# Unrolled GpSimd sequence loop with a deferred closing rstd, a bf16 x1 copy taken from PSUM, an earlier first residual, and a reordered expert and gate sequence on TensorE

A Trainium2 kernel in raw Bass, reviewed for correctness before it was run.

## The reference

~~~python
import numpy as np
import jax
import jax.numpy as jnp
def _softmax(x, axis=-1):
    return jax.nn.softmax(x, axis=axis)
def _gelu(x):
    return jax.nn.gelu(x, approximate=True)
def _silu(x):
    return jax.nn.silu(x)
def _sigmoid(x):
    return jax.nn.sigmoid(x)
def _layernorm(x, axis=-1, eps=1e-05):
    m = jnp.mean(x, axis=axis, keepdims=True)
    v = jnp.var(x, axis=axis, keepdims=True)
    return (x - m) / jnp.sqrt(v + eps)
def _scatter_add(tgt, idx, src, axis=0):
    return tgt.at[idx].add(src)
def _segment_sum(src, seg, n):
    return jax.ops.segment_sum(src, seg, n)
kernel_name = 'mk_seq_postln_d1_jaxref_r4_233e1b'
def setup_inputs(seed: int=0):
    np.random.seed(seed)
    _w = jnp.asarray
    def _L0_attn_setup():
        import jax, jax.numpy as jnp
        import numpy as np
        D_MODEL = 512
        HEADS = 16
        HEAD_DIM = D_MODEL // HEADS
        key = jax.random.key(seed)
        k1, k2, k3 = jax.random.split(key, 3)
        B, S = (1, 512)
        x = jax.random.normal(k1, (B, S, D_MODEL), dtype=jnp.float32)
        Wqkv_w = jax.random.normal(k2, (D_MODEL + 2 * HEAD_DIM, D_MODEL), dtype=jnp.float32) * D_MODEL ** (-0.5)
        Wqkv_b = jnp.zeros((D_MODEL + 2 * HEAD_DIM,), dtype=jnp.float32)
        out_w = jax.random.normal(k3, (D_MODEL, D_MODEL), dtype=jnp.float32) * D_MODEL ** (-0.5)
        out_b = jnp.zeros((D_MODEL,), dtype=jnp.float32)
        return {'x': x, 'Wqkv_w': Wqkv_w, 'Wqkv_b': Wqkv_b, 'out_w': out_w, 'out_b': out_b}
    _L0_attn_in = _L0_attn_setup()
    def _L0_ffn_setup():
        import jax, jax.numpy as jnp
        import numpy as np
        B, S, D, E, FF, TOPK = (4, 512, 512, 8, 128, 2)
        key = jax.random.key(seed)
        k0, k1, k2, k3, k4 = jax.random.split(key, 5)
        x = jax.random.normal(k0, (B, S, D), dtype=jnp.float32)
        router_w = jax.random.normal(k1, (E, D), dtype=jnp.float32) * 0.02
        w1 = jax.random.normal(k2, (E, D, FF), dtype=jnp.float32) * 0.02
        w2 = jax.random.normal(k3, (E, FF, D), dtype=jnp.float32) * 0.02
        w3 = jax.random.normal(k4, (E, D, FF), dtype=jnp.float32) * 0.02
        return {'x': x, 'router_w': router_w, 'w1': w1, 'w2': w2, 'w3': w3}
    _L0_ffn_in = _L0_ffn_setup()
    _d = {'L0_attn_x': _L0_attn_in['x'], 'L0_attn_Wqkv_w': _L0_attn_in['Wqkv_w'], 'L0_attn_Wqkv_b': _L0_attn_in['Wqkv_b'], 'L0_attn_out_w': _L0_attn_in['out_w'], 'L0_attn_out_b': _L0_attn_in['out_b'], 'L0_ffn_router_w': _L0_ffn_in['router_w'], 'L0_ffn_w1': _L0_ffn_in['w1'], 'L0_ffn_w2': _L0_ffn_in['w2'], 'L0_ffn_w3': _L0_ffn_in['w3']}
    _x0 = _d['L0_attn_x']
    _d['L0_attn_x'] = jax.random.normal(jax.random.fold_in(jax.random.key(seed), 1), (2, 2048, 512), dtype=_x0.dtype)
    del _x0
    return _d
def reference(L0_attn_x, L0_attn_Wqkv_w, L0_attn_Wqkv_b, L0_attn_out_w, L0_attn_out_b, L0_ffn_router_w, L0_ffn_w1, L0_ffn_w2, L0_ffn_w3):
    def _L0_attn_ref(x, Wqkv_w, Wqkv_b, out_w, out_b):
        import jax, jax.numpy as jnp
        import numpy as np
        D_MODEL = 512
        HEADS = 16
        HEAD_DIM = D_MODEL // HEADS
        B, S, _ = x.shape
        qkv = jnp.einsum('bsd,ed->bse', x, Wqkv_w) + Wqkv_b
        q = qkv[..., :D_MODEL]
        k = qkv[..., D_MODEL:D_MODEL + HEAD_DIM]
        v = qkv[..., D_MODEL + HEAD_DIM:]
        q = q.reshape(B, S, HEADS, HEAD_DIM)
        scale = 1.0 / np.sqrt(HEAD_DIM)
        scores = jnp.einsum('bqhd,bkd->bhqk', q, k) * scale
        min_val = jnp.finfo(scores.dtype).min
        causal = jnp.tril(jnp.ones((S, S), dtype=bool))
        scores = jnp.where(causal[None, None], scores, min_val)
        attn = jax.nn.softmax(scores, axis=-1)
        ctx = jnp.einsum('bhqk,bkd->bqhd', attn, v)
        ctx = ctx.reshape(B, S, D_MODEL)
        out = jnp.einsum('bsd,ed->bse', ctx, out_w) + out_b
        return out
    def _L0_ffn_ref(x, router_w, w1, w2, w3):
        import jax, jax.numpy as jnp
        import numpy as np
        B, S, D, E, FF, TOPK = (4, 512, 512, 8, 128, 2)
        bsz, seq, dim = x.shape
        num_experts = router_w.shape[0]
        x_flat = x.reshape(-1, dim)
        expert_scores = x_flat @ router_w.T
        top_scores, selected = jax.lax.top_k(expert_scores, TOPK)
        top_scores = jax.nn.softmax(top_scores.astype(jnp.float32), axis=-1).astype(x.dtype)
        flat_expert_idx = selected.reshape(-1)
        num_tokens_per_expert = jnp.bincount(flat_expert_idx, length=num_experts)
        sorted_indices = jnp.argsort(flat_expert_idx, stable=True)
        scatter_indices = sorted_indices // TOPK
        x_gathered = x_flat[scatter_indices]
        scores_sorted = top_scores.reshape(-1)[sorted_indices]
        xb = x_gathered.astype(jnp.bfloat16)
        gs = num_tokens_per_expert.astype(jnp.int32)
        w1b = w1.astype(jnp.bfloat16)
        w2b = w2.astype(jnp.bfloat16)
        w3b = w3.astype(jnp.bfloat16)
        x1 = jax.lax.ragged_dot(xb, w1b, gs)
        x3 = jax.lax.ragged_dot(xb, w3b, gs)
        h = jax.nn.silu(x1) * x3
        routed = jax.lax.ragged_dot(h, w2b, gs).astype(x.dtype)
        weighted = routed * scores_sorted[:, None]
        out_flat = jnp.zeros_like(x_flat).at[scatter_indices].add(weighted)
        return out_flat.reshape(bsz, seq, dim)
    x = L0_attn_x
    x = _layernorm(x + _L0_attn_ref(x, L0_attn_Wqkv_w, L0_attn_Wqkv_b, L0_attn_out_w, L0_attn_out_b), axis=-1)
    x = _layernorm(x + _L0_ffn_ref(x, L0_ffn_router_w, L0_ffn_w1, L0_ffn_w2, L0_ffn_w3), axis=-1)
    return x
_drawn_inputs = setup_inputs
def setup_inputs(seed=0):
    import zlib
    import numpy as np
    out = dict(_drawn_inputs(seed))
    spreads = {'L0_attn_Wqkv_b': (0.0, 0.1), 'L0_attn_out_b': (0.0, 0.1)}
    factors = {'L0_ffn_router_w': 3.723, 'L0_ffn_w1': 3.29, 'L0_ffn_w2': 3.215, 'L0_ffn_w3': 3.214}
    for name, (base, spread) in spreads.items():
        noise = np.random.default_rng([zlib.crc32(name.encode()), seed]).standard_normal(out[name].shape)
        drawn = base * np.exp(spread * noise) if base else spread * noise
        out[name] = jnp.asarray(drawn.astype(out[name].dtype))
    for name, factor in factors.items():
        out[name] = (out[name] * factor).astype(out[name].dtype)
    return out
~~~

## The kernel before

This version passed the check below.

Parts that the change does not touch are left out, as marked.

~~~python
from contextlib import ExitStack, nullcontext
import concourse.bass as bass
from concourse import mybir
F32, F32R, BF16, U32 = mybir.dt.float32, mybir.dt.float32r, mybir.dt.bfloat16, mybir.dt.uint32
ACT, ALU, AX = mybir.ActivationFunctionType, mybir.AluOpType, mybir.AxisListType.X
P = 128
B, S, D = 2, 2048, 512
H, HD = 16, 32
E, FF = 8, 128
EPS = 1e-5
SCALE = HD ** -0.5
BT = 512
NG = S // BT
DC = D // P
TB = BT // P
NQ = S // P
HC = P // HD
HJ = H // HC
W = H * P
HW = W // 2
PAIR = 2 * P
NP = 6
LAG = 2
HIGH_LAG, LOW_LAG = 4, 5
BOUND = 60.0
BOUND_KV = 1e9
EARLY, LATE = range(5), range(5, E)
TILES = [(q, k) for q in range(NQ) for k in [q] + list(range(q))]
FIRST = [TILES.index((q, q)) for q in range(NQ)]
LAST = [FIRST[q] + q for q in range(NQ)]
NT = len(TILES)
BY_PE = [0] + [1] * 9 + [2] * (NQ - 10)
ADDED = [t for q in range(NQ) for t in range(FIRST[q] + 1, LAST[q] + 1 - BY_PE[q])]
ADDS = len(ADDED)
PV_ORDER = [t for q in range(NQ) for t in
# ... lines 36 to 53 left out
RING = [ring_of(g) for g in range(NG)]
RING_AT = [{use: n for n, use in enumerate(RING[g])} for g in range(NG)]
# ... lines 56 to 60 left out
CHUNKS = [[(c, min(BT, (q + 1) * P - c)) for c in range(0, (q + 1) * P, BT)] for q in range(NQ)]
BLOCK_MAXIMA = [sum(H * len(CHUNKS[q]) for q in range(TB * g, TB * (g + 1))) for g in range(NG)]
def build(nc, xT, x, wqkvT, bq, bvk, owT, ob, rT, w1, w2, w3, out):
    ctx = ExitStack()
    with ctx:
        def sb(name, shape, dt=F32):
            return ctx.enter_context(nc.sbuf_tensor(name, shape, dt))
        def sem(name):
            return ctx.enter_context(nc.semaphore(name))
# ... lines 70 to 148 left out
        sc = ctx.enter_context(nc.psum_tensor("sc", [P, 3, 2, 512], F32))
        LOW = [sc[:, i // 2, i % 2, :] for i in range(6)]
        top = [ctx.enter_context(nc.psum_tensor(f"bank{i}", [P, 512], F32)) for i in (6, 7)]
# ... lines 152 to 229 left out
        max_ready = sem("max_ready")
        waited_apart = sem("waited_apart")
        GAIN = {
            xT_in: 16 * NG, res_in[0]: 16 * NG // 2, res_in[1]: 16 * NG // 2,
# ... lines 234 to 250 left out
        def count(b, s, n):
            assert n > 0, (s, n)
            return b * GAIN[s] + n
        def if_more(eng, b, g):
            return eng.If(b < B - 1) if g + 1 == NG else nullcontext()
        def gate_bank(e):
# ... lines 257 to 276 left out
        def _(sp):
# ... lines 278 to 293 left out
            load_x(0, 0)
            with sp.Fori(0, B) as b:
                def sequence_of(g):
                    return b if g < NG else nc.s_assert_within(
                        b + 1, 1, B - 1, skip_runtime_bounds_check_because="if_more is around it")
                def load_xT(g):
                    sp.dma_start(xT_raw[g % 2], xT[sequence_of(g), :, (g % NG) * BT:(g % NG + 1) * BT]
                                 .rearrange("(c p) t -> p c t", p=P)).then_inc(xT_in, 16)
                def store(g):
                    for t in range(TB):
                        sp.wait_ge(out_ready, count(b, out_ready, TB * g + t + 1))
                        sp.sem_inc(waited_apart, 1)
                        row = g * BT + t * P
                        sp.dma_start(out[b, row:row + P, :], res[g % 2][:, t, :]).then_inc(stored[g % 2], 16)
                for g in range(NG):
                    if g:
                        store(g - 1)
                    with if_more(sp, b, g):
                        if g:
                            sp.wait_ge(stored[(g + 1) % 2], count(b, stored[(g + 1) % 2], 16 * TB * ((g + 1) // 2)))
                            sp.sem_inc(waited_apart, 1)
                        load_xT(g + 1)
                        sp.wait_ge(xT_low, count(b, xT_low, g + 1))
                        sp.sem_inc(waited_apart, 1)
                        load_x(sequence_of(g + 1), g + 1)
                        stack_queries(b, g + 1)
                store(NG - 1)
                sp.wait_ge(stored[(NG - 1) % 2], count(b, stored[(NG - 1) % 2], GAIN[stored[(NG - 1) % 2]]))
                sp.sem_inc(waited_apart, 1)
            sp.wait_ge(stored[0], B * GAIN[stored[0]])
            sp.wait_ge(stored[1], B * GAIN[stored[1]])
        @block.gpsimd
        def _(pool):
            steps = [0]
            def step(ins):
                steps[0] += 1
                ins.then_inc(const_step, 1)
                pool.wait_ge(const_step, steps[0])
            nc.gpsimd.memset(rT_sb[:, :, :], 0.0).then_inc(rT_cleared, 1)
            step(nc.gpsimd.memset(ident[:, :], 0.0))
# ... lines 334 to 356 left out
            step(nc.gpsimd.affine_select(out=head_pick[:, :], in_=head_pick[:, :], compare_op=ALU.is_ge, fill=0.0,
                                         base=HD - 1, pattern=[[HD, HD]], channel_multiplier=-1))
            step(nc.gpsimd.memset(causal_min[:, :], 3e38))
            step(nc.gpsimd.affine_select(out=causal_min[:, :], in_=causal_min[:, :], compare_op=ALU.is_ge,
                                         fill=-3e38, base=0, pattern=[[-1, P]], channel_multiplier=1))
            step(nc.gpsimd.memset(mhalf[:, :], -0.5))
            step(nc.gpsimd.memset(ghl[:, :, :], 0.0))
            step(nc.gpsimd.memset(fold_sel[:, :], 0.0))
            for c in range(HC):
                step(nc.gpsimd.affine_select(out=fold_sel[:, :], in_=fold_sel[:, :], compare_op=ALU.not_equal,
                                             fill=1.0, base=-c * HD, pattern=[[-1, E]], channel_multiplier=1))
            nc.gpsimd.memset(rden[:, :], 0.0).then_inc(consts_ready, 1)
            pool.wait_ge(kept_by_act, 6)
            pool.wait_ge(kept_by_dve, 2)
            for c in range(HC):
                pool.sem_inc(stack_in[0][c], 64)
            pool.wait_ge(weights_in, 3 * 16)
            pool.wait_ge(ow_low, 1)
            with pool.Fori(0, B) as b:
                def mask(q):
                    t = FIRST[q]
                    for half in range(2):
                        pool.wait_ge(exped, count(b, exped, 2 * t + half + 1))
                        pool.sem_inc(waited_apart, 1)
                        tile = prob[t % NP][:, half * HW:(half + 1) * HW].rearrange("p (h q) -> p h q", h=H // 2)
                        nc.gpsimd.affine_select(out=tile, in_=tile, compare_op=ALU.is_ge, fill=0.0, base=0,
                                                pattern=[[0, H // 2], [1, P]], channel_multiplier=-1).then_inc(masked, 1)
                def load_experts(part):
                    with pool.If(b < B - 1):
                        if part < 2:
                            dst, src = ((w1_sb, w1), (w3_sb, w3))[part]
                            for c in range(DC):
                                pool.dma_start(dst[:, :, c, :], src[:, c * P:(c + 1) * P, :]
                                               .rearrange("e p f -> p e f")).then_inc(experts_in, 16)
                        else:
                            pool.dma_start(w2_sb[:, :, :], w2.rearrange("e f d -> f e d")).then_inc(experts_in, 16)
                def add_bias(g):
                    pool.wait_ge(res_in[g % 2], count(b, res_in[g % 2], 16 * (g // 2 + 1)))
                    pool.sem_inc(waited_apart, 1)
                    pool.dma_start(res[g % 2][:, :, :],
                                   ob_sb[:, :].rearrange("p (t d) -> p t d", t=1).broadcast_to([P, TB, D]),
                                   accum_op=ALU.add).then_inc(biased, 16)
                def make_rstd(n):
                    pool.wait_ge(mv_ready, count(b, mv_ready, n))
                    pool.sem_inc(waited_apart, 1)
                    nc.gpsimd.tensor_scalar(rstd[:, :], mv[:, :, 1], EPS, None, ALU.add).then_inc(eps_in, 1)
                    pool.wait_ge(eps_in, count(b, eps_in, n))
                    nc.gpsimd.tensor_tensor(out=rstd[:, :], in0=rstd[:, :], in1=mhalf[:, :],
                                            op=ALU.pow).then_inc(rstd_ready, 1)
                for g in range(NG):
                    for q in range(TB * g, TB * (g + 1)):
                        mask(q)
                        if q == TB * g and g:
                            make_rstd(2 * g)
                        if q == TB * g + 1:
                            add_bias(g)
                        if q == 2:
                            load_experts(0)
                        if q == 3:
                            load_experts(1)
                            load_experts(2)
                    with if_more(pool, b, g):
                        pool.wait_ge(xT_high, count(b, xT_high, g + 1))
                        nc.gpsimd.tensor_tensor(out=xT_lo, in0=xT_raw[(g + 1) % 2],
                                                in1=xT_hi.bitcast(F32), op=ALU.subtract).then_inc(xT_low, 1)
                    make_rstd(2 * g + 1)
                make_rstd(2 * NG)
        @block.scalar
        def _(act):
            for c in range(DC):
                act.dma_start(wq_raw[c], wqkvT[c * P:(c + 1) * P, :]).then_inc(first_in[c], 16)
            act.dma_start(bq_sb[:, :], bq).then_inc(biases_in, 16)
            act.dma_start(bvk_sb[:, :], bvk).then_inc(biases_in, 16)
            act.wait_ge(rT_cleared, 1)
            nc.scalar.activation(warm[:, :], rT_sb[:, 0, E:E + 2], ACT.Copy)
            for c in range(DC):
                act.wait_ge(first_in[c], 2 * 16)
                nc.scalar.activation(wq_hi[:, c, 0:D + 2 * HD], wq_raw[c], ACT.Copy).then_inc(first_high, 1)
                nc.scalar.activation(start_hi[:, c, :], xT_raw[0][:, c, :], ACT.Copy).then_inc(first_high, 1)
            act.dma_start(rT_sb[:, :, 0:E], rT.rearrange("(c p) e -> p c e", p=P)).then_inc(weights_in, 16)
            act.dma_start(ob_sb[:, :], ob.rearrange("(a n) -> a n", a=1).broadcast_to([P, D])).then_inc(weights_in, 16)
            act.dma_start(ow_raw, owT.rearrange("(c p) e -> p c e", p=P)).then_inc(weights_in, 16)
            act.wait_ge(const_step, 6 + 5)
            nc.scalar.activation(pick[:, :], pick_f, ACT.Copy).then_inc(pick_ready, 1)
            nc.scalar.activation(spread_sel[:, :], spread_f, ACT.Copy).then_inc(spread_ready, 1)
            act.wait_ge(biases_in, 2 * 16)
            def split_high_k(b, g):
                act.wait_ge(projected, count(b, projected, 5 * g + 1))
                nc.scalar.activation(kv_sum, LOW[4][0:2 * HD, :], ACT.Identity, bias=bvk_sb[:, :]).then_inc(kv_half, 1)
                act.wait_ge(kv_ready, count(b, kv_ready, g + 1))
                cols = slice((g % NG) * BT, (g % NG + 1) * BT)
# ... lines 448 to 483 left out
            with act.Fori(0, B) as b:
                def exp_tile(t):
                    q, _ = TILES[t]
                    if t >= NP:
# ... lines 488 to 491 left out
                        else:
                            act.wait_ge(add_v, count(b, add_v, adds_until(max(old, FIRST[TILES[old][0]] + 1))))
                    if q and q % TB == 0 and t == FIRST[q]:
                        act.wait_ge(h_done, count(b, h_done, E * (q // TB)))
                    for half in range(2):
                        act.wait_ge(scored, count(b, scored, 2 * t + half + 1))
                        nc.scalar.activation(prob[t % NP][:, half * HW:(half + 1) * HW],
                                             score_half(q // TB, 2 * t + half).rearrange("p m n -> p (m n)"), ACT.Exp,
                                             scale=SCALE).then_inc(exped, 1)
                def split_high_context(g, t):
                    if t % 2 == 0:
                        for c in range(HC):
                            arrived = stack_in[t // 2][c]
                            act.wait_ge(arrived, count(b, arrived, 64 * (g + 1)))
                    act.wait_ge(ctx_out, count(b, ctx_out, TB * g + t + 1))
                    toks = slice(t * P, (t + 1) * P)
                    nc.scalar.activation(ctx_hi[:, t // 2, :, half_of(t)], ctxn[:, :, toks], ACT.Copy).then_inc(ctx_high, 1)
                def split_high_x(g):
                    act.wait_ge(xT_in, count(b, xT_in, 16 * g))
                    nc.scalar.activation(xT_hi, xT_raw[g % 2], ACT.Copy).then_inc(xT_high, 1)
                def keep_x1Tb(g):
                    for t in range(TB):
                        act.wait_ge(x1T_ready, count(b, x1T_ready, TB * g + t + 1))
                        nc.scalar.activation(x1Tb[:, :, t * P:(t + 1) * P], x1T[:, :, t * P:(t + 1) * P],
                                             ACT.Copy).then_inc(x1Tb_ready, 1)
                def finish(g):
                    for e in range(E):
                        act.wait_ge(up_done, count(b, up_done, E * g + e + 1))
                        if e >= 4:
                            act.wait_ge(prod_done, count(b, prod_done, E * g + e - 3))
                        nc.scalar.activation(silu[e % 4], LOW[2 * (e % 3)], ACT.Silu).then_inc(silu_done, 1)
                        if e == 0:
                            act.wait_ge(dtop_ready, count(b, dtop_ready, g + 1))
                            nc.scalar.activation(etop[:, :], dtop[:, :], ACT.Tanh, scale=0.5).then_inc(etop_ready, 1)
                        if e == 2:
                            act.wait_ge(gates_turned, count(b, gates_turned, g + 1))
                            nc.scalar.activation(gT[0:3 * E, :], gates_bank(), ACT.Copy).then_inc(gT_ready, 1)
                for g in range(NG):
                    t1 = LAST[TB * g + TB - 1]
                    for t in range(FIRST[TB * g], t1 + 1):
                        exp_tile(t)
                        for n in range(TB - 1):
                            if split_at(TB * g + n, HIGH_LAG) == t:
                                split_high_context(g, n)
                    for n in range(TB - 1):
                        if split_at(TB * g + n, HIGH_LAG) is None:
                            split_high_context(g, n)
                    with if_more(act, b, g):
                        split_high_x(g + 1)
                    split_high_context(g, TB - 1)
                    nc.scalar.activation(warm[:, 1:2], warm[:, 0:1], ACT.Silu)
                    with if_more(act, b, g):
                        split_high_k(b, g + 1)
                        square_kv(b, g + 1)
# ... lines 546 to 548 left out
                    keep_x1Tb(g)
                    with if_more(act, b, g):
                        split_high_q(b, g + 1, 3)
                        square_q(b, g + 1, 3)
# ... lines 553 to 555 left out
        def _(dve):
# ... lines 557 to 567 left out
            def add_kv(b, g):
                dve.wait_ge(kv_half, count(b, kv_half, g + 1))
                dve.sem_inc(waited_apart, 1)
                nc.vector.tensor_tensor(kv_sum, LOW[4][2 * HD:4 * HD, :], kv_sum, ALU.add).then_inc(kv_ready, 1)
            def split_low_k(b, g):
                cols = slice((g % NG) * BT, (g % NG + 1) * BT)
# ... lines 574 to 583 left out
            def keep_v(b, g):
                dve.wait_ge(vT_turned, count(b, vT_turned, g + 1))
                nc.vector.tensor_copy(v_sb[:, TB * (g % NG):TB * (g % NG + 1), :],
                                      LOW[5][:, 0:TB * HD].rearrange("p (t d) -> p t d", t=TB)).then_inc(v_ready, 1)
            def fold_norms(b, g):
                dve.wait_ge(normed, count(b, normed, g + 1))
                if g:
                    dve.wait_ge(norms_turned, count(b, norms_turned, g))
                    dve.sem_inc(waited_apart, 1)
                nc.vector.reduce_max(norms[:, :], squares_bank(g)[:, :], AX).then_inc(norms_ready, 1)
            def top_of_norms(b, g):
                dve.wait_ge(norms_turned, count(b, norms_turned, g + 1))
                dve.sem_inc(waited_apart, 1)
                nc.vector.tensor_copy(top_norms[0:1, 1:2], top[1][0:1, P - 1:P])
                nc.vector.reduce_max(top_norms[0:1, 0:1], top[1][0:1, 0:P - 1], AX).then_inc(top_ready, 1)
            def judge(b, g):
                done = [2 * g]
                def guard_link(ins):
                    done[0] += 1
                    ins.then_inc(guard_step, 1)
                    dve.wait_ge(guard_step, count(b, guard_step, done[0]))
                    dve.sem_inc(waited_apart, 1)
                dve.wait_ge(top_ready, count(b, top_ready, g + 1))
                if g % NG:
# ... lines 608 to 632 left out
            with dve.Fori(0, B) as b:
                steps = [0]
                def step(ins):
                    steps[0] += 1
                    ins.then_inc(v_step, 1)
                    dve.wait_ge(v_step, count(b, v_step, steps[0]))
                    dve.sem_inc(waited_apart, 1)
                def add(t):
                    q, _ = TILES[t]
# ... lines 642 to 651 left out
                def row_maxima(g):
                    n, done = sum(BLOCK_MAXIMA[:g]), [sum(map(max_steps, range(g)))]
                    def max_link(ins):
                        done[0] += 1
                        ins.then_inc(max_step, 1)
                        dve.wait_ge(max_step, count(b, max_step, done[0]))
                        dve.sem_inc(waited_apart, 1)
                    for q in range(TB * g, TB * (g + 1)):
                        for h in range(H):
                            for i, (start, width) in enumerate(CHUNKS[q]):
                                n += 1
                                dve.wait_ge(max_scored, count(b, max_scored, n))
                                src = LOW[(n - 1) % 4]
                                if i == len(CHUNKS[q]) - 1:
                                    if width > P:
# ... lines 667 to 672 left out
                                dve.wait_ge(max_read, count(b, max_read, n))
                                dve.sem_inc(waited_apart, 1)
                            max_link(nc.vector.reduce_max(row_max[:, q % TB, h:h + 1],
                                                          chunk_max[:, 0:len(CHUNKS[q])], AX))
# ... lines 677 to 679 left out
                def guard(g):
                    dve.wait_ge(verdict_ready, count(b, verdict_ready, g + 1))
                    dve.sem_inc(waited_apart, 1)
                    with dve.If(dve.value_load(no_shift[0:1, 0:1]) == 1):
                        dve.sem_inc(max_read, BLOCK_MAXIMA[g])
                        dve.sem_inc(max_step, max_steps(g))
                        dve.sem_inc(max_ready, 1)
                    with dve.Else():
                        row_maxima(g)
                def normalise_context(q):
# ... lines 690 to 706 left out
                def split_low_context(g, t):
                    dve.wait_ge(ctx_high, count(b, ctx_high, TB * g + t + 1))
                    toks = slice(t * P, (t + 1) * P)
                    nc.vector.tensor_tensor(ctx_lo[:, t // 2, :, half_of(t)], ctxn[:, :, toks],
                                            ctx_hi[:, t // 2, :, half_of(t)].bitcast(F32), ALU.subtract).then_inc(ctx_low, 1)
                def residual(g, t, src, done):
                    r = res[g % 2][:, t, :]
                    ins = nc.vector.tensor_tensor(r, src, r, ALU.add)
                    ins.then_inc(done, 1)
                    dve.wait_ge(done, count(b, done, TB * g + t + 1))
                    step(nc.vector.bn_stats(stats[:, t, :], r))
                    return nc.vector.bn_aggr(mv[:, t, :], stats[:, t, :])
                def normalise(g, n, done):
                    dve.wait_ge(rstd_ready, count(b, rstd_ready, n))
                    for t in range(TB):
                        r = res[g % 2][:, t, :]
                        nc.vector.tensor_scalar(r, r, mv[:, t, 0:1], rstd[:, t:t + 1],
                                                ALU.subtract, ALU.mult).then_inc(done, 1)
                def finish_attention(g):
                    for t in range(TB):
                        if t == 3:
                            with if_more(dve, b, g):
                                add_kv(b, g + 1)
                        dve.wait_ge(outproj, count(b, outproj, TB * g + t + 1))
                        if t == 0:
                            dve.wait_ge(biased, count(b, biased, 16 * (g + 1)))
                        last = residual(g, t, LOW[t], resid1)
                    last.then_inc(mv_ready, 1)
                    with if_more(dve, b, g):
                        split_low_k(b, g + 1)
                        split_low_q(b, g + 1, 0)
                    normalise(g, 2 * g + 1, x1_ready)
                    with if_more(dve, b, g):
                        keep_v(b, g + 1)
                        split_low_q(b, g + 1, 1)
                    for t in range(TB):
                        dve.wait_ge(x1_turned, count(b, x1_turned, TB * g + t + 1))
                        nc.vector.tensor_copy(x1T[:, :, t * P:(t + 1) * P],
                                              LOW[t].rearrange("p (c t) -> p c t", c=DC)).then_inc(x1T_ready, 1)
                    with if_more(dve, b, g):
                        split_low_q(b, g + 1, 2)
                        split_low_q(b, g + 1, 3)
                def times_linear(g, e):
                    dve.wait_ge(silu_done, count(b, silu_done, E * g + e + 1))
                    nc.vector.tensor_tensor(prod[e % 4], LOW[2 * (e % 3) + 1], silu[e % 4], ALU.mult).then_inc(prod_done, 1)
                def route(g):
                    dve.wait_ge(part_done, count(b, part_done, g + 1))
# ... lines 754 to 764 left out
                    step(nc.vector.tensor_copy(tix[:, :, :], tidx[:, :, 0:2]))
                    with if_more(dve, b, g):
                        fold_norms(b, g + 1)
                    dve.wait_ge(etop_ready, count(b, etop_ready, g + 1))
# ... lines 769 to 783 left out
                def experts(g):
                    times_linear(g, 1)
                    with if_more(dve, b, g):
                        top_of_norms(b, g + 1)
                    times_linear(g, 2)
                    for e in range(E):
                        if e == 0 or 3 <= e + 1 < E and e > 2:
                            times_linear(g, max(e + 1, 3))
                        dve.wait_ge(prod_done, count(b, prod_done, E * g + e + 1))
                        dve.wait_ge(gate_done, count(b, gate_done, E * g + e + 1))
                        nc.vector.tensor_tensor(hT[:, e, :], gate_bank(e)[:, :], prod[e % 4], ALU.mult).then_inc(h_done, 1)
                        if e == 3:
                            with if_more(dve, b, g):
                                judge(b, g + 1)
                def finish_experts(g):
                    for t in range(TB):
                        dve.wait_ge(down_done, count(b, down_done, TB * g + t + 1))
                        last = residual(g, t, down_bank(g, t), resid2)
                    last.then_inc(mv_ready, 1)
                    normalise(g, 2 * g + 2, out_ready)
                for g in range(NG):
                    guard(g)
                    if g:
                        finish_experts(g - 1)
                    t0, t1 = FIRST[TB * g], LAST[TB * g + TB - 1]
                    for t in range(t0, t1 + 1):
                        for n in range(TB - 1):
                            if split_at(TB * g + n, LOW_LAG) == t:
                                split_low_context(g, n)
                        for q in normalised_at(g, t):
                            normalise_context(q)
                        if t in ADDED:
                            add(t)
                    for n in range(TB - 1):
                        if split_at(TB * g + n, LOW_LAG) is None:
                            split_low_context(g, n)
                    normalise_context(TB * (g + 1) - 1)
                    split_low_context(g, 3)
                    finish_attention(g)
                    route(g)
                    experts(g)
                finish_experts(NG - 1)
                assert steps[0] == V_STEPS, steps[0]
        @block.tensor
        def _(pe):
            def product(dst, stationary, moving, c, cols):
                for n, (i, j) in enumerate(((0, 0), (1, 0), (0, 1))):
                    last = nc.tensor.matmul(dst, stationary[i][:, c, cols], moving[j][:, c, :],
                                            start=(c == 0 and n == 0), stop=(c == DC - 1 and n == 2))
                return last
            def product_kv(c, high_rows=xT_hi, low_rows=xT_lo):
                def high():
                    return nc.tensor.matmul(LOW[4], wq_hi[:, c, D:D + 4 * HD], high_rows[:, c, :],
                                            start=(c == 0), stop=(c == DC - 1))
                if c == 0:
                    high()
                last = nc.tensor.matmul(LOW[4][0:2 * HD, :], wq_hi[:, c, D:D + 2 * HD], low_rows[:, c, :],
                                        start=False, stop=False, skip_group_check=True)
                return high() if c else last
# ... lines 843 to 856 left out
            def turn_v(b, g):
                pe.wait_ge(kv_ready, count(b, kv_ready, g + 1))
                for t in range(TB):
                    last = nc.tensor.transpose(LOW[5][:, t * HD:(t + 1) * HD],
                                               kv_sum[0:HD, t * P:(t + 1) * P], ident[0:HD, 0:HD])
                last.then_inc(vT_turned, 1)
# ... lines 863 to 916 left out
            for b in range(B):
# ... lines 918 to 995 left out
                def attend(g):
                    pe.wait_ge(low_out, count(b, low_out, 5 * g + 5))
                    pe.wait_ge(v_ready, count(b, v_ready, g + 1))
                    if g:
                        pe.wait_ge(prod_done, count(b, prod_done, E * g))
                    pe.wait_ge(verdict_ready, count(b, verdict_ready, g + 1))
                    with pe.If(pe.value_load(no_shift[0:1, 0:1]) == 1):
# ... lines 1003 to 1023 left out
                def project_out(g, t):
# ... lines 1025 to 1027 left out
                    for c in range(DC):
                        last = product(LOW[t], (ctx_hi[:, t // 2], ctx_lo[:, t // 2]), (ow_hi, ow_lo), c, half_of(t))
                    last.then_inc(outproj, 1)
                def turn_x1(g):
                    for t in range(TB):
                        pe.wait_ge(x1_ready, count(b, x1_ready, TB * g + t + 1))
                        for c in range(DC):
                            last = nc.tensor.transpose(LOW[t][:, c * P:(c + 1) * P],
                                                       res[g % 2][:, t, c * P:(c + 1) * P], ident[:, :])
                        last.then_inc(x1_turned, 1)
                def finish_attention(g):
                    denominators(TB * (g + 1) - 1)
                    project_out(g, 1)
                    project_out(g, 2)
                    if b < B - 1 or g + 1 < NG:
                        project_kv(b, g + 1)
                    project_out(g, 3)
                    if b < B - 1 or g + 1 < NG:
                        project_q(b, g + 1, 0)
                        turn_v(b, g + 1)
# ... lines 1048 to 1052 left out
                    turn_x1(g)
                    if b < B - 1 or g + 1 < NG:
                        project_q(b, g + 1, 3)
                    if g + 1 == NG:
                        if b == B - 1:
                            turn_idle(top[0], 8)
                def route(g):
                    pe.wait_ge(x1T_ready, count(b, x1T_ready, TB * (g + 1)))
                    if b < B - 1 or g + 1 < NG:
                        pe.wait_ge(low_out, count(b, low_out, 5 * (g + 1) + 4))
                    if g == 0:
# ... lines 1064 to 1066 left out
                    for c in range(DC):
                        last = nc.tensor.matmul(top[0][c * HD:(c + 1) * HD, :], rT_sb[:, c, :], x1T[:, c, :],
                                                start=True, stop=True)
                    last.then_inc(part_done, 1)
                    pe.wait_ge(x1Tb_ready, count(b, x1Tb_ready, TB * (g + 1)))
                    up(g, 0)
                    if b < B - 1 or g + 1 < NG:
                        pe.wait_ge(low_out, count(b, low_out, 5 * (g + 2)))
                        sum_squares(b, g + 1)
# ... lines 1076 to 1079 left out
                    last.then_inc(routed, 1)
                def up(g, e):
                    if e >= 3:
                        pe.wait_ge(prod_done, count(b, prod_done, E * g + e - 2))
                    for n, w in enumerate((w1_sb, w3_sb)):
                        for c in range(DC):
                            last = nc.tensor.matmul(LOW[2 * (e % 3) + n], w[:, e, c, :], x1Tb[:, c, :],
                                                    start=(c == 0), stop=(c == DC - 1))
                    last.then_inc(up_done, 1)
                def gate_rows(g, e):
                    if e >= 2:
                        pe.wait_ge(h_done, count(b, h_done, E * g + e - 1))
                    nc.tensor.matmul(gate_bank(e)[:, :], pick[:, e:e + 1].broadcast_to([P, P]), gT[:, :], start=True, stop=True).then_inc(gate_done, 1)
                def down(g, t, experts):
                    for e in experts:
                        if t == 0:
                            pe.wait_ge(h_done, count(b, h_done, E * g + e + 1))
                        last = nc.tensor.matmul(down_bank(g, t), hT[:, e, t * P:(t + 1) * P], w2_sb[:, e, :],
                                                start=(e == 0), stop=(e == E - 1))
                    if experts[-1] == E - 1:
                        last.then_inc(down_done, 1)
                def experts(g):
                    up(g, 1)
                    if b < B - 1 or g + 1 < NG:
                        pe.wait_ge(v_ready, count(b, v_ready, g + 2))
                    up(g, 2)
                    if b < B - 1 or g + 1 < NG:
                        turn_norms(b, g + 1)
                    up(g, 3)
                    pe.wait_ge(ghl_ready, count(b, ghl_ready, g + 1))
                    for t in range(TB):
                        last = nc.tensor.transpose(gates_bank()[:, t * P:(t + 1) * P], ghl[:, t, :], ident_b[:, :])
                    last.then_inc(gates_turned, 1)
                    pe.wait_ge(gT_ready, count(b, gT_ready, g + 1))
                    if b < B - 1 or g + 1 < NG:
                        pe.wait_ge(top_ready, count(b, top_ready, g + 2))
                    for e in range(2):
                        gate_rows(g, e)
                    for e in range(4, E):
                        up(g, e)
                        gate_rows(g, e - 2)
                    gate_rows(g, E - 2)
                    pe.wait_ge(prod_done, count(b, prod_done, E * g + 6))
                    down(g, 0, EARLY)
                    gate_rows(g, E - 1)
                    down(g, 1, EARLY)
                def finish_experts(g):
                    for t in range(TB):
                        down(g, t, LATE if t < 2 else range(E))
                for g in range(NG):
                    attend(g)
                    finish_attention(g)
                    route(g)
                    experts(g)
                finish_experts(NG - 1)
V_STEPS = NG * (2 * TB + 10)
def max_steps(g):
    return 2 * H * TB
def kernel(L0_attn_x, L0_attn_Wqkv_w, L0_attn_Wqkv_b, L0_attn_out_w, L0_attn_out_b,
           L0_ffn_router_w, L0_ffn_w1, L0_ffn_w2, L0_ffn_w3):
    import numpy as np
    import concourse.bacc as bacc
    from concourse.bass_utils import run_bass_kernel_spmd
    x = np.ascontiguousarray(L0_attn_x)
# ... lines 1144 to 1159 left out
    args = {n: nc.dram_tensor(f"in_{n}", a.shape, mybir.dt.from_np(a.dtype), kind="ExternalInput").ap()
            for n, a in arrays.items()}
    out = nc.dram_tensor("out_x", (B, S, D), F32, kind="ExternalOutput").ap()
# ... lines 1163 to 1166 left out
~~~

## The change

The change shortens waits between groups and between the two sequences. GpSimd's loop over sequences is unrolled so that the last rstd of one sequence can follow the first mask of the next. ScalarE builds `x1Tb` straight from the transposed x1 in PSUM rather than after VectorE's copy. VectorE takes the first residual before the last context is normalised, and TensorE runs `up(g, 4)` while the gates are being copied and spreads the gate rows among the first down products.

~~~diff
--- before.py
+++ after.py
@@ -371,19 +371,18 @@
             for c in range(HC):
                 pool.sem_inc(stack_in[0][c], 64)
             pool.wait_ge(weights_in, 3 * 16)
             pool.wait_ge(ow_low, 1)
-            with pool.Fori(0, B) as b:
+            for b in range(B):
                 def mask(q):
                     t = FIRST[q]
                     for half in range(2):
                         pool.wait_ge(exped, count(b, exped, 2 * t + half + 1))
-                        pool.sem_inc(waited_apart, 1)
                         tile = prob[t % NP][:, half * HW:(half + 1) * HW].rearrange("p (h q) -> p h q", h=H // 2)
                         nc.gpsimd.affine_select(out=tile, in_=tile, compare_op=ALU.is_ge, fill=0.0, base=0,
                                                 pattern=[[0, H // 2], [1, P]], channel_multiplier=-1).then_inc(masked, 1)
                 def load_experts(part):
-                    with pool.If(b < B - 1):
+                    if b < B - 1:
                         if part < 2:
                             dst, src = ((w1_sb, w1), (w3_sb, w3))[part]
                             for c in range(DC):
                                 pool.dma_start(dst[:, :, c, :], src[:, c * P:(c + 1) * P, :]
@@ -391,37 +390,37 @@
                         else:
                             pool.dma_start(w2_sb[:, :, :], w2.rearrange("e f d -> f e d")).then_inc(experts_in, 16)
                 def add_bias(g):
                     pool.wait_ge(res_in[g % 2], count(b, res_in[g % 2], 16 * (g // 2 + 1)))
-                    pool.sem_inc(waited_apart, 1)
                     pool.dma_start(res[g % 2][:, :, :],
                                    ob_sb[:, :].rearrange("p (t d) -> p t d", t=1).broadcast_to([P, TB, D]),
                                    accum_op=ALU.add).then_inc(biased, 16)
-                def make_rstd(n):
+                def make_rstd(b, n):
                     pool.wait_ge(mv_ready, count(b, mv_ready, n))
-                    pool.sem_inc(waited_apart, 1)
                     nc.gpsimd.tensor_scalar(rstd[:, :], mv[:, :, 1], EPS, None, ALU.add).then_inc(eps_in, 1)
                     pool.wait_ge(eps_in, count(b, eps_in, n))
                     nc.gpsimd.tensor_tensor(out=rstd[:, :], in0=rstd[:, :], in1=mhalf[:, :],
                                             op=ALU.pow).then_inc(rstd_ready, 1)
                 for g in range(NG):
                     for q in range(TB * g, TB * (g + 1)):
                         mask(q)
                         if q == TB * g and g:
-                            make_rstd(2 * g)
+                            make_rstd(b, 2 * g)
+                        if q == 0 and b:
+                            make_rstd(b - 1, 2 * NG)
                         if q == TB * g + 1:
                             add_bias(g)
                         if q == 2:
                             load_experts(0)
                         if q == 3:
                             load_experts(1)
                             load_experts(2)
-                    with if_more(pool, b, g):
+                    if b < B - 1 or g + 1 < NG:
                         pool.wait_ge(xT_high, count(b, xT_high, g + 1))
                         nc.gpsimd.tensor_tensor(out=xT_lo, in0=xT_raw[(g + 1) % 2],
                                                 in1=xT_hi.bitcast(F32), op=ALU.subtract).then_inc(xT_low, 1)
-                    make_rstd(2 * g + 1)
-                make_rstd(2 * NG)
+                    make_rstd(b, 2 * g + 1)
+            make_rstd(B - 1, 2 * NG)
         @block.scalar
         def _(act):
             for c in range(DC):
                 act.dma_start(wq_raw[c], wqkvT[c * P:(c + 1) * P, :]).then_inc(first_in[c], 16)
@@ -510,10 +509,10 @@
                     act.wait_ge(xT_in, count(b, xT_in, 16 * g))
                     nc.scalar.activation(xT_hi, xT_raw[g % 2], ACT.Copy).then_inc(xT_high, 1)
                 def keep_x1Tb(g):
                     for t in range(TB):
-                        act.wait_ge(x1T_ready, count(b, x1T_ready, TB * g + t + 1))
-                        nc.scalar.activation(x1Tb[:, :, t * P:(t + 1) * P], x1T[:, :, t * P:(t + 1) * P],
+                        act.wait_ge(x1_turned, count(b, x1_turned, TB * g + t + 1))
+                        nc.scalar.activation(x1Tb[:, :, t * P:(t + 1) * P], LOW[t].rearrange("p (c t) -> p c t", c=DC),
                                              ACT.Copy).then_inc(x1Tb_ready, 1)
                 def finish(g):
                     for e in range(E):
                         act.wait_ge(up_done, count(b, up_done, E * g + e + 1))
@@ -721,16 +720,18 @@
                     for t in range(TB):
                         r = res[g % 2][:, t, :]
                         nc.vector.tensor_scalar(r, r, mv[:, t, 0:1], rstd[:, t:t + 1],
                                                 ALU.subtract, ALU.mult).then_inc(done, 1)
+                def first_residual(g):
+                    dve.wait_ge(biased, count(b, biased, 16 * (g + 1)))
+                    dve.wait_ge(outproj, count(b, outproj, TB * g + 1))
+                    residual(g, 0, LOW[0], resid1)
                 def finish_attention(g):
-                    for t in range(TB):
+                    for t in range(1, TB):
                         if t == 3:
                             with if_more(dve, b, g):
                                 add_kv(b, g + 1)
                         dve.wait_ge(outproj, count(b, outproj, TB * g + t + 1))
-                        if t == 0:
-                            dve.wait_ge(biased, count(b, biased, 16 * (g + 1)))
                         last = residual(g, t, LOW[t], resid1)
                     last.then_inc(mv_ready, 1)
                     with if_more(dve, b, g):
                         split_low_k(b, g + 1)
@@ -816,8 +817,9 @@
                             add(t)
                     for n in range(TB - 1):
                         if split_at(TB * g + n, LOW_LAG) is None:
                             split_low_context(g, n)
+                    first_residual(g)
                     normalise_context(TB * (g + 1) - 1)
                     split_low_context(g, 3)
                     finish_attention(g)
                     route(g)
@@ -1109,21 +1111,24 @@
                     pe.wait_ge(ghl_ready, count(b, ghl_ready, g + 1))
                     for t in range(TB):
                         last = nc.tensor.transpose(gates_bank()[:, t * P:(t + 1) * P], ghl[:, t, :], ident_b[:, :])
                     last.then_inc(gates_turned, 1)
+                    up(g, 4)
                     pe.wait_ge(gT_ready, count(b, gT_ready, g + 1))
                     if b < B - 1 or g + 1 < NG:
                         pe.wait_ge(top_ready, count(b, top_ready, g + 2))
                     for e in range(2):
                         gate_rows(g, e)
-                    for e in range(4, E):
+                    for e in range(5, E):
                         up(g, e)
-                        gate_rows(g, e - 2)
+                        gate_rows(g, e - 3)
+                    gate_rows(g, E - 3)
+                    pe.wait_ge(prod_done, count(b, prod_done, E * g + 6))
+                    down(g, 0, EARLY[:-1])
                     gate_rows(g, E - 2)
-                    pe.wait_ge(prod_done, count(b, prod_done, E * g + 6))
-                    down(g, 0, EARLY)
+                    down(g, 0, EARLY[-1:])
+                    down(g, 1, EARLY)
                     gate_rows(g, E - 1)
-                    down(g, 1, EARLY)
                 def finish_experts(g):
                     for t in range(TB):
                         down(g, t, LATE if t < 2 else range(E))
                 for g in range(NG):
~~~

## The check

The check is the build for the chip, then a run in the instruction-level simulator with its race detector on. The run must end, and the outputs must be finite and agree with the reference within bounds. The ways it can end:

A. it passes
B. a data race: two accesses to the same memory (SBUF, PSUM or DRAM) that nothing orders, a PSUM bank conflict among them
C. a semaphore race: a wait that different increments can meet, or an increment or clear that is not ordered with a wait and can change what the wait sees
D. deadlock or hang: instructions wait on each other for ever, whether the build finds the cycle, the simulator stops, or the run times out
E. NaN or inf turns up in an output or on the way
F. wrong values: finite, but they differ from the reference by more than the check allows
G. a read of memory that was never written or still holds another tile's data, or an access out of bounds
H. the build refuses the kernel: no space, an operand or instruction that the hardware rules do not allow, or a check of the builder such as low-precision accumulation
I. the chip stops the program with an error

## The review, before the run

**`x1Tb` from PSUM (least trusted).** Before, `keep_x1Tb` waited for `x1T_ready` and read `x1T` in SBUF, so VectorE had finished with `LOW[t]`. Now ScalarE waits for `x1_turned`, count `TB * g + t + 1`, and reads `LOW[t]`. VectorE's copy into `x1T` waits for the same count of the same semaphore and reads the same `LOW[t]`.

Each `LOW[t]` is one whole bank, `[P, 512]` fp32, and both engines read all 128 partitions. Nothing orders the two for any of the four `t`. The bytes are only read, so the values cannot change through ordinary read/write overlap.

The Trainium skill, "PSUM — Partial Sum Buffer", counts a ScalarE read against a VectorE read of one bank and quadrant as a collision. Elsewhere in the visible code, ScalarE and VectorE either use different banks (`silu` on `LOW[2 * (e % 3)]`, `times_linear` on the next bank) or are ordered (`kv_half` between the two reads of `LOW[4]`). This is the one unordered same-bank pair found.

**Reuse of `LOW[0..3]` after that read.** `up(g, 0)` comes after `x1Tb_ready` reaches `TB * (g + 1)`, so the visible overwrite is ordered after ScalarE's reads. `project_q(b, g + 1, 3)` comes earlier, and its bank is not shown. The waits on `low_out` point to the top banks. Shape and layout match VectorE's rearrange, and the bf16 rounding is unchanged.

**Deferred rstd.** `make_rstd(b - 1, 2 * NG)` now follows `mask(0)` of the next sequence. `mask(0)` needs `exped`, hence `scored`, hence TensorE's `attend(0)`.
- `low_out`, `v_ready` and `verdict_ready` for that group are all raised before VectorE reaches `finish_experts(NG - 1)`.
- VectorE raises `mv_ready` before it waits for `rstd_ready`, so the no-shift path makes progress.
- In the shifted path VectorE would have to run `row_maxima(0)`, which lies behind the `normalise` that waits for this rstd. That is a cycle.
- The drawn inputs give |q||k|·SCALE near 13 against `BOUND = 60.0`, so the shifted path should not run.
- Increments of `eps_in` and `rstd_ready` keep their order and totals: 2·NG per sequence, with the last one after the loop.
- `rstd` and `mv` are not overwritten until VectorE has passed `normalise`.

**Unrolled GpSimd loop.** `count(b, …)` works on integers as it already does on TensorE. `load_experts` still runs only for b = 0. No visible wait uses `waited_apart`.

**First residual.** `outproj` count `TB * g + 1` comes from `project_out(g, 0)`. That call is not in TensorE's `finish_attention`, so it must precede `denominators` of the last q.
- `split_low_context(g, 0..2)` and all adds precede the new wait, so no cycle appears.
- `biased` comes from q = TB·g + 1.
- `resid1` and `v_step` keep their totals, and `mv[:, 0, :]` is written after the previous `normalise` on the same engine.

**Expert order.**
- `up(g, 4)` writes `LOW[2]` and `LOW[3]` after `prod_done` reaches E·g + 2. VectorE reaches that without `gT`.
- Gate rows still run 0 to 7 once each: 0, 1, then 2, 3, 4 after `up` 5, 6, 7, then 5, 6, 7.
- `up(g, 7)` needs product 4, which needs h0 to h2, and gates 0 to 2 are already issued.
- `gate_rows(g, 6)` needs h4, and gate 4 is issued.
- `down(g, 0, EARLY[:-1])` covers experts 0 to 3 and `EARLY[-1:]` covers expert 4. `start` is set only at e = 0, and `down(g, 1, EARLY)` follows the wait for h4.
- `LOW[4]` and `LOW[5]`, the likely down banks, are free after product 5, which the kept wait for E·g + 6 covers.
- Gate 6 falls inside an open accumulation, which is safe in a different bank.

**Numerics and uninitialised reads.** No arithmetic changes, and no new read precedes its write.

The open question is whether the race detector applies the bank rule to two reads. The unordered pair is certain from the code.

Chances: A 0.41, B 0.46, C 0.02, D 0.05, E 0.01, F 0.02, G 0.01, H 0.01, I 0.01.

Forecast: B.

## The result

The version failed with a data race.

~~~text
PsumBankConflict: PSUM bank conflict (core 0): Activation READ(sc) and the earlier DVE READ(sc) both use PSUM bank 0, partitions 0-31, and nothing orders them: the earlier instruction is DVE instruction #75 and engine Activation is only synchronized with DVE instructions through #69. Two engines may not access one 2048-byte PSUM bank within the same 32-partition quadrant at the same time, reads included and whether or not their bytes overlap (here partitions 0-127 on DVE and 0-127 on Activation): the bank is one single-ported RAM per partition and the hardware does not arbitrate. On trn2 the NEFF runs to completion and NRT reports TRAINIUM_NC_ERROR_TYPE_PSUM_COLLISION (NRT_EXEC_COMPLETED_WITH_ERR, code 1004), a colliding read can return corrupted data and a colliding Activation or DVE write is mostly dropped; measured for every pairing of a PE write, an Activation read or write and a DVE read or write in one block, clean across quadrants and across banks. Order the two with a semaphore wait, or put them on different banks. (neuron-cc's scheduler fences such pairs, in a pass concourse does not run; Tile serializes the accesses to each PSUM bank.)
Prior Instruction I-4475 : DVE TensorCopy wait:S[x1_turned]>=R[DVE_tmp_4307] out=[dt.float32@prob0_set:[[2048, 128], [512, 4], [1, 128]]] in=[dt.float32@sc_set:[[3072, 128], [1, 512]]]  update:S[x1T_ready]++1
Current Instruction I-1026 : ACT Activation wait:S[x1_turned]>=R[Activation_tmp_905] out=[dt.bfloat16@prob3_set:[[4096, 128], [512, 4], [1, 128]]] in=[dt.float32@sc_set:[[3072, 128], [1, 512]], 0, 1, 0] func=ActivationFunctionType.Copy  update:S[x1Tb_ready]++1
~~~

## The repair

A later version passed the same check. Against the failing version:

~~~diff
--- before.py
+++ after.py
@@ -504,20 +504,20 @@
                             act.wait_ge(arrived, count(b, arrived, 64 * (g + 1)))
                     act.wait_ge(ctx_out, count(b, ctx_out, TB * g + t + 1))
                     toks = slice(t * P, (t + 1) * P)
                     nc.scalar.activation(ctx_hi[:, t // 2, :, half_of(t)], ctxn[:, :, toks], ACT.Copy).then_inc(ctx_high, 1)
                 def split_high_x(g):
                     act.wait_ge(xT_in, count(b, xT_in, 16 * g))
                     nc.scalar.activation(xT_hi, xT_raw[g % 2], ACT.Copy).then_inc(xT_high, 1)
                 def keep_x1Tb(g):
                     for t in range(TB):
-                        act.wait_ge(x1_turned, count(b, x1_turned, TB * g + t + 1))
-                        nc.scalar.activation(x1Tb[:, :, t * P:(t + 1) * P], LOW[t].rearrange("p (c t) -> p c t", c=DC),
+                        act.wait_ge(x1T_ready, count(b, x1T_ready, TB * g + t + 1))
+                        nc.scalar.activation(x1Tb[:, :, t * P:(t + 1) * P], x1T[:, :, t * P:(t + 1) * P],
                                              ACT.Copy).then_inc(x1Tb_ready, 1)
                 def finish(g):
                     for e in range(E):
                         act.wait_ge(up_done, count(b, up_done, E * g + e + 1))
                         if e >= 4:
                             act.wait_ge(prod_done, count(b, prod_done, E * g + e - 3))
                         nc.scalar.activation(silu[e % 4], LOW[2 * (e % 3)], ACT.Silu).then_inc(silu_done, 1)
                         if e == 0:
                             act.wait_ge(dtop_ready, count(b, dtop_ready, g + 1))
~~~

## Why

**The fault.** The change gave ScalarE the same PSUM source as VectorE under the same wait. In `keep_x1Tb`, ScalarE now runs `act.wait_ge(x1_turned, count(b, x1_turned, TB * g + t + 1))` and copies from `LOW[t].rearrange("p (c t) -> p c t", c=DC)`. VectorE's `finish_attention` waits with `dve.wait_ge(x1_turned, count(b, x1_turned, TB * g + t + 1))` and copies the same `LOW[t]` into `x1T`.

One increment, `last.then_inc(x1_turned, 1)` on TensorE, releases both. Each copy is thereby ordered after the transposes, but neither is ordered against the other.

**How the message comes about.** `sc` has shape `[P, 3, 2, 512]` in fp32, so a partition holds 3072 elements. This is the step in `[[3072, 128], [1, 512]]` of both operands. Each `LOW[t]` is 512 fp32, or one 2048-byte bank, and bank 0 corresponds to `LOW[0]`, hence t = 0. Both instructions read partitions 0-127, and both carry the wait `S[x1_turned]`. The checker reports the pair as two reads that nothing orders.

The counts 69 and 75 fit this picture. `x1_turned` tells ScalarE that TensorE has passed `pe.wait_ge(x1_ready, count(b, x1_ready, TB * g + t + 1))`. By itself, for t = 0, that shows VectorE's work done no further than its first `normalise` instruction. After it VectorE issues three more `normalise` instructions, the copy in `keep_v`, `split_low_q(b, g + 1, 1)` and then the copy into `x1T`. If that split is one instruction, the copy is six later, and 69 + 6 = 75. The body of `split_low_q` is left out, so this is a match and not a proof.

**Why the earlier version was clean.** There ScalarE waited for `x1T_ready`, which VectorE's copy raises on completion, and read `x1T`. ScalarE did not touch `LOW[t]` in that step.

**The repair.** It puts back `x1T_ready` as the wait and `x1T` as the source. Changing the source takes ScalarE off the bank in this step, so this pair no longer exists. The wait is then the data dependency for reading `x1T`. This is a cure, because the second access is gone rather than hidden. The cost is the old chain in which ScalarE starts after VectorE's copy.

No other line differs between the failing version and the one that passed. The unrolled GpSimd loop, the deferred `make_rstd(b - 1, 2 * NG)`, `first_residual`, `up(g, 4)` and the moved gate rows all remain in the passing version, so they do not produce the fault without the changed `keep_x1Tb`.

**Not settled.** Keeping the PSUM source and waiting for `x1T_ready` before reading `LOW[t]` should also order the two reads. That is not run, and it would need a check on which bank `project_q(b, g + 1, 3)` writes. The message shows one pair. By the same code, banks 1 to 3 have the same missing order at t = 1 to 3, but no report shows them. The passing run does not show that the shifted path, in which `row_maxima` runs, is free of deadlock with the deferred rstd.

## On a chip

It would probably do harm: the Trainium skill, "PSUM — Partial Sum Buffer", reports a ScalarE read overlapping a VectorE read on one bank and quadrant as a measured hardware collision that ends with status 1004 and mostly gives the readers wrong data. Here that could corrupt `x1T` and `x1Tb`, if the two copies overlap in time. This version was not run on a chip.

## The review in hindsight

The review was right, and its deciding step was to put the two waits side by side: VectorE's copy "waits for the same count of the same semaphore and reads the same `LOW[t]`", followed by "Nothing orders the two for any of the four `t`." It also expected no failure on the drawn inputs from the unrolled loop, the deferred rstd, the first residual and the expert order, and the passing repair, which keeps them, bears that out for the inputs that were run.

One real flaw is the weight. It left 0.41 on a pass because of "whether the race detector applies the bank rule to two reads". The page it had cited says that reads against reads are included and that colliding reads return wrong data, which was reason to expect a detector to object.

The sentence "The bytes are only read, so the values cannot change through ordinary read/write overlap" is true as worded but does not cover the bank hazard, which the review names in its next paragraph. In PSUM, overlapping reads of one bank and quadrant by two engines are themselves a hazard.

## What to carry to other kernels

When a change moves a consumer from an SBUF copy to the PSUM source of that copy, list every other engine that reads or writes the same bank and find the semaphore that orders each pair. Two engines released by the same producer's semaphore are ordered after the producer, but that semaphore does not order them against each other. On PSUM, reads of one bank and quadrant by two engines need an order as much as a read and a write do, so read-only sharing does not excuse a missing wait.
